# A change to a kernel

A Trainium2 kernel in raw Bass. Each change is traced through the code before it is run; then its result is given, and at the end why.

## The inputs

From the reference program:

~~~python
kernel_name = 'mk_prb_d1_jaxref_r4_49d362'
~~~

The reference program's inputs, by name, type and shape:

~~~text
L0_attn_x: float32 [4, 512, 512]
L0_attn_Win: float32 [2048, 512]
L0_attn_Wconv: float32 [1024, 1, 4]
L0_attn_bconv: float32 [1024]
L0_attn_Wx: float32 [160, 1024]
L0_attn_Wdt: float32 [1024, 128]
L0_attn_bdt: float32 [1024]
L0_attn_Wout: float32 [512, 1024]
L0_attn_A_log: float32 [1024, 16]
L0_attn_D: float32 [1024]
L0_ffn_w_gating: float32 [2, 512, 2048]
L0_ffn_w_linear: float32 [2048, 512]
~~~

## The kernel

This version passes the check below. Parts that the changes do not touch are left out, as marked.

~~~python
from contextlib import ExitStack
import concourse.bass as bass
from concourse import mybir
F32 = mybir.dt.float32
F32R = mybir.dt.float32r
BF16 = mybir.dt.bfloat16
FP8 = mybir.dt.float8e4
U8 = mybir.dt.uint8
ALU = mybir.AluOpType
ACT = mybir.ActivationFunctionType
P = 128
B, L, H = 4, 512, 512
DI, N, TAPS, R = 1024, 16, 4, 128
HID = 2048
T = B * L
HT = H // P
LT = L // P
KU = DI // P
# ... lines 19 to 21 left out
C_TAP, C_BCONV, C_BDT, C_D, NCOL = 0, 4, 5, 6, 7
CHUNK = 2048
CHUNKS = (2 * H // P * HID + HID // P * H) // CHUNK
CHUNKS_PER_B = CHUNKS // B
NS = 2
G = N // NS
G_AHEAD = G - 2
G_PER_B = G_AHEAD // (B - 1)
SLOTS = 4
# ... lines 31 to 50 stand in the diff
OUT_A_ADDED = {(5, 4): 0, (5, 15): 1, (6, 4): 2, (7, 4): 3}
LIN_COPIED = {(5, 15): 0, (6, 12): 1, (6, 15): 2, (7, 13): 3}
GELU_USED = (4, 4, 4, 4, 4)
BACK = 4
def build(nc, x, xT, win_hs, win_gate, wdt, wx, cols, alog, wffn, wout, outT):
    dram = [nc.dram_tensor(name, shape, dt, kind="Internal").ap() for name, shape, dt in (
        ("xnT_d", [B, P, HT * L], F32), ("xn8_d", [B, P, HT * L], U8), ("unit_d", [B * KU, P, 3 * L], F32),
        ("bc_d", [B, 2 * N, L], F32), ("w8_d", [CHUNKS, P, CHUNK], U8))]
    with ExitStack() as both:
        ident = both.enter_context(nc.sbuf_tensor("ident", [P, P], F32))
        neg_a = both.enter_context(nc.sbuf_tensor("neg_a", [P, KU, N], F32))
# ... lines 62 to 76 stand in the diff
        def ps(name, shape):
            return ctx.enter_context(nc.psum_tensor(name, shape, F32))
        def sem(name):
            return ctx.enter_context(nc.semaphore(name))
        x_rest = c_head
        stats = sb("stats", [P, LT, 6])
        moments = sb("moments", [P, LT, 2])
        vare, sd, rstd, newton = (sb(n, [P, LT]) for n in ("vare", "sd", "rstd", "newton"))
# ... lines 85 to 104 left out
        bc = sb("bc", [2 * N, L])
# ... lines 106 to 110 left out
        tp = [ps(f"tp{i}", [P, L]) for i in range(2)]
# ... lines 112 to 121 left out
        tp_ready, xnT_ready, xnT_stored = sem("tp_ready"), sem("xnT_ready"), sem("xnT_stored")
# ... lines 123 to 129 left out
        hsd_ready, hsd_stored = sem("hsd_ready"), [sem(f"hsd_stored{i}") for i in range(2)]
        ssm_copied, bc_stored = sem("ssm_copied"), sem("bc_stored")
        dt_mm, z_ready, exp_done, soft_ready = sem("dt_mm"), sem("z_ready"), sem("exp_done"), sem("soft_ready")
# ... lines 133 to 138 stand in the diff
            return tensor[bass.ds(n, 1), :, :].rearrange("o p n -> p (o n)")
        def run_batches(eng, body):
            with eng.Fori(0, B - 1) as b:
                body(b, False)
            body(B - 1, True)
        @block.sync
        def _(sp):
            def wait(semaphore, value):
                sp.wait_ge(semaphore, value)
                sp.sem_inc(waited, 1)
# ... lines 149 to 170 left out
            def body(b, last):
                def chunk(i):
                    c = b * CHUNKS_PER_B + i
                    wait(w8_ready, c + 1)
# ... lines 175 to 177 left out
                if last:
                    for i in range(2):
                        wait(hsd_stored[i], 16 * (B - 1) * (KU // 2) + 16)
                        wait(dt_du_stored[i], 16 * (B - 1) * (KU // DTS) + 16)
                    wait(win_split, KU)
                    wait(xn_used, B)
                wait(xnT_ready, b * HT + HT + 2)
                sp.dma_start(row(xnT_d, b), xnT[:, :, :].rearrange("p k l -> p (k l)")).then_inc(xnT_stored, 16)
                sp.dma_start(row(xn8_d, b), xn8[:, :, :].rearrange("p k l -> p (k l)")).then_inc(xn8_stored, 16)
                for k in range(KU):
                    if k % 3 == 0:
                        chunk(k // 3)
                    wait(hsd_ready, b * KU + k + 2)
                    sp.dma_start(row(unit_d, b * KU + k)[:, 2 * L:3 * L], hsd[:, k % 2, :]).then_inc(hsd_stored[k % 2], 16)
                    if last and k < G_AHEAD:
                        sp.dma_start(c_head[:, k * NS:(k + 1) * NS, :].rearrange("p n l -> p (n l)"),
                                     bc_d[0:1, N + k * NS:N + (k + 1) * NS, :].rearrange("o n l -> o (n l)").broadcast_to([P, NS * L])
                                     ).then_inc(c_loaded[k], 16)
                    elif last:
                        u = k - G_AHEAD
                        sp.dma_start(unit[:, u, :, :].rearrange("p w l -> p (w l)"), row(unit_d, u)).then_inc(unit_loaded[u], 16)
                wait(ssm_copied, b + 1)
                sp.dma_start(row(bc_d, b), bc[:, :]).then_inc(bc_stored, 16)
                if not last:
                    wait(bc_stored, 32)
                    first, states = b * (G_PER_B * NS), G_PER_B * NS
                    sp.dma_start(b_head[:, bass.ds(first, states), :].rearrange("p n l -> p (n l)"),
                                 bc_d[0:1, bass.ds(first, states), :].rearrange("o n l -> o (n l)").broadcast_to([P, states * L])
                                 ).then_inc(b_head_loaded, 16)
                for k in range(KU):
                    wait(du_ready, b * KU + k + 1 + KU)
# ... lines 209 to 211 left out
            for stored in (xnT_stored, xn8_stored, bc_stored):
                wait(stored, 16 * B + 16)
            wait(w8_stored, 16 * CHUNKS + 16)
            for stored in hsd_stored:
                wait(stored, 16 * B * (KU // 2) + 16)
            for stored in dt_du_stored:
                wait(stored, 16 * B * (KU // DTS) + 16)
        @block.gpsimd
        def _(pool):
            nc.gpsimd.memset(ident[:, :], 0.0).then_inc(ident_zero, 1)
# ... lines 222 to 230 left out
            def body(b, last):
# ... lines 232 to 235 left out
                for k in range(KU):
                    pool.wait_ge(dt_ready, b * KU + k + 1 + KU)
                    nc.gpsimd.tensor_tensor(dt_du[:, k % DTS, 1, :], dt_du[:, k % DTS, 0, :], hs[:, k, :], ALU.mult).then_inc(du_ready, 1)
            run_batches(pool, body)
        @block.vector
        def _(dve):
            LN_LINKS, CONV_LINKS = 7, TAPS - 2
            links = [0]
            def link(ins):
                links[0] += 1
                ins.then_inc(dve_done, 1)
                dve.wait_ge(dve_done, links[0])
            def statistics(x_tile):
                for t in range(LT):
                    ins = nc.vector.bn_stats(out=stats[:, t, :], in_=x_tile(t))
                link(ins)
                dve.sem_inc(waited, 1)
                for t in range(LT):
                    ins = nc.vector.bn_aggr(out=moments[:, t, :], in_=stats[:, t, :])
                link(ins)
                nc.vector.tensor_scalar(vare[:, :], moments[:, :, 1], EPS, None, ALU.add).then_inc(var_ready, 1)
            def normalise(b, x_tile):
# ... lines 258 to 263 left out
                for t in range(LT):
                    ins = nc.vector.tensor_scalar(xn[:, t, :], x_tile(t), moments[:, t, 0:1], rstd[:, t:t + 1],
                                                  ALU.subtract, ALU.mult)
                ins.then_inc(xn_ready, 1)
            def low_tiles(b, first, last):
                for h in range(first, last):
                    dve.wait_ge(xnT_ready, b * HT + h + 1 + 2)
                    nc.vector.tensor_tensor(xnT_lo[:, h, :], xnT[:, h, :], xnT_hi[:, h, :], ALU.subtract).then_inc(lo_ready, 1)
            dve.sem_inc(dt_ready, KU)
# ... lines 273 to 281 left out
            def convolve(b, k):
                dve.wait_ge(tap_ready, b * KU + k + 1)
                for back in range(1, TAPS):
                    ins = nc.vector.scalar_tensor_tensor(
# ... lines 286 to 290 left out
                ins.then_inc(conv_ready, 1)
            convolve(0, 0)
            dve.wait_ge(neg_a_ready, 1)
            nc.vector.tensor_scalar(neg_a[:, :, :], neg_a[:, :, :], -1.0, None, ALU.mult).then_inc(neg_a_ready, 1)
            dve.wait_ge(x_rest_loaded, 16 * (B - 1))
            def body(b, last):
# ... lines 297 to 299 left out
                for k in range(KU):
# ... lines 301 to 307 left out
                    if k in (1, 4, 7):
# ... lines 309 to 311 left out
                        dve.sem_inc(waited, 1)
# ... lines 313 to 316 left out
                def capped(k):
# ... lines 318 to 320 left out
                    nc.vector.tensor_scalar(soft[:, k % 3, :], z_bank[k % 3][:, :], cols_sb[:, k, C_BDT:C_BDT + 1], Z_CAP,
                                            ALU.add, ALU.min).then_inc(z_ready, 1)
# ... lines 323 to 326 left out
                for k in range(KU):
                    dve.wait_ge(soft_ready, b * KU + k + 1)
                    dve.wait_ge(dt_du_stored[k % DTS], b * (16 * KU // DTS) + 16 * (k // DTS) + 16)
                    nc.vector.scalar_tensor_tensor(
                        out=dt_du[:, k % DTS, 0, :], in0=z_bank[k % 3][:, :], scalar=cols_sb[:, k, C_BDT:C_BDT + 1],
                        in1=soft[:, k % 3, :], op0=ALU.add, op1=ALU.max).then_inc(dt_ready, 1)
# ... lines 333 to 338 left out
        def _(act):
            def copy_tiles(b, first, last):
                for h in range(first, last):
# ... lines 342 to 347 left out
                    nc.scalar.activation(xnT[:, h, :], tp[h % 2][:, :], ACT.Copy).then_inc(xnT_ready, 1)
# ... lines 349 to 351 left out
            act.sem_inc(xnT_ready, 2)
            act.sem_inc(ssm_summed, 2)
            act.sem_inc(du_ready, KU)
            act.sem_inc(hsd_ready, 1)
# ... lines 356 to 358 left out
            nc.scalar.activation(wx_hi[:, :, :], wx_sb, ACT.Copy).then_inc(wx_hi_ready, 1)
            def newest_tap(b, k):
# ... lines 361 to 363 left out
                nc.scalar.activation(conv[:, k % 2, :], proj[k % 3][:, :], ACT.Identity,
                                     bias=cols_sb[:, k, C_BCONV:C_BCONV + 1],
                                     scale=cols_sb[:, k, C_TAP + TAPS - 1:C_TAP + TAPS]).then_inc(tap_ready, 1)
            newest_tap(0, 0)
            act.wait_ge(alog_loaded, 16)
            nc.scalar.activation(neg_a[:, :, :], neg_a[:, :, :], ACT.Exp).then_inc(neg_a_ready, 1)
            def body(b, last):
# ... lines 371 to 376 left out
                def high_part(k):
                    act.wait_ge(hs_ready, b * KU + k + 1)
                    act.wait_ge(ssm_summed, b * KU + k + 1)
                    nc.scalar.activation(hs_hi[:, k % 2, :], hs[:, k, :], ACT.Copy).then_inc(hs_hi_ready, 1)
                def skip_term(k):
                    act.wait_ge(hs_ready, b * KU + k + 1)
                    act.wait_ge(hsd_stored[k % 2], b * (16 * KU // 2) + 16 * (k // 2) + 16)
                    nc.scalar.activation(hsd[:, k % 2, :], hs[:, k, :], ACT.Copy,
                                         scale=cols_sb[:, k, C_D:C_D + 1]).then_inc(hsd_ready, 1)
# ... lines 386 to 402 left out
                nc.scalar.activation(dtin[:, :], dt_ps[:, :], ACT.Copy)
                nc.scalar.activation(bc[:, :], bc_ps[0:2 * N, :], ACT.Copy).then_inc(ssm_copied, 1)
                nc.scalar.preload_act_table_set("natural_log_exp_and_others")
                if not last:
                    copy_tiles(b + 1, HT - 1, HT)
                skip_term(KU - 1)
                for k in range(KU):
                    act.wait_ge(z_ready, b * KU + k + 1)
                    nc.scalar.activation(soft[:, k % 3, :], soft[:, k % 3, :], ACT.Exp).then_inc(exp_done, 1)
                    act.wait_ge(exp_done, b * KU + k + 1)
# ... lines 413 to 418 stand in the diff
            def transposes(b, first, last):
                for h in range(first, last):
                    if h == 0:
                        pe.wait_ge(xn_ready, b + 1)
                    pe.wait_ge(xnT_ready, b * HT + h + 1)
                    for t in range(LT):
                        ins = nc.tensor.transpose(tp[h % 2][:, t * P:(t + 1) * P], xn[:, t, h * P:(h + 1) * P], ident[:, :])
                    ins.then_inc(tp_ready, 1)
            def products(bank, hi, lo, high, low, start, stop):
                nc.tensor.matmul(bank, hi, low, start=start, stop=False)
                nc.tensor.matmul(bank, lo, high, start=False, stop=False)
                return nc.tensor.matmul(bank, hi, high, start=False, stop=stop)
            def project(b, k):
                if k >= 3:
                    pe.wait_ge(conv_ready, b * KU + k - 2)
                if k == 0:
                    pe.wait_ge(xnT_ready, b * HT + HT + 2)
                    pe.wait_ge(lo_ready, b * HT + HT)
                pe.wait_ge(win_split, k + 1)
                for h in range(HT):
                    part = slice(h * P, (h + 1) * P)
                    ins = products(proj[k % 3][:, :], win_hi[:, k, part], win_lo[:, k, part], xnT_hi[:, h, :], xnT_lo[:, h, :],
                                   h == 0, h == HT - 1)
                    if k == 0 and h == 0:
                        ins.then_inc(xn_used, 1)
# ... lines 444 to 449 stand in the diff
            project(0, 1)
            pe.wait_ge(const_loaded, 32)
            pe.wait_ge(wx_split, 1)
            pe.wait_ge(wdt_loaded, 16)
            def body(b, last):
                def ssm_inputs(k):
# ... lines 456 to 460 left out
                    products(bc_ps[0:2 * N, :], wx_hi[:, k, R:], wx_lo[:, k, R:], high, low, k == 0, k == KU - 1
# ... lines 462 to 467 left out
                for k in range(2, KU):
                    project(b, k)
# ... lines 470 to 475 stand in the diff
                if not last:
                    transposes(b + 1, 2, 3)
                ssm_inputs(KU - 1)
                if not last:
                    transposes(b + 1, 3, 4)
                pe.wait_ge(ssm_copied, b + 1)
                for k in range(KU):
# ... lines 483 to 488 stand in the diff
    def group(first, name, h=0):
        for c in range(4):
            pieces[max(first + c, 0)].append((name, h, c))
    if k < FFN_UNITS:
        for i in range(2 * HIDS[k]):
            pieces[FFN[k] + i].append(("ffn", i, 0))
    if k < HT:
        group(OUT_B[k], "out_b", k)
# ... lines 497 to 502 stand in the diff
    order = []
    for k in range(KU):
        for pieces in pe_pieces(k):
            order += [(k, name, h) for name, h, c in pieces if c == 0]
    plan = {}
    for n, group in enumerate(order):
        twice = [(g, True, i) for i, g in enumerate(order)] + [(g, False, i) for i, g in enumerate(order[:n])]
        plan[group] = (n % BANKS, [(g, wrapped) for g, wrapped, i in reversed(twice) if i % BANKS == n % BANKS][:3])
# ... lines 511 to 517 stand in the diff
            return ctx.enter_context(nc.sbuf_tensor(name, shape, dt))
        def ps(name, shape):
            return ctx.enter_context(nc.psum_tensor(name, shape, F32))
        def sem(name):
            return ctx.enter_context(nc.semaphore(name))
        b_all = [b_head[:, g * NS:(g + 1) * NS, :] for g in range(G_AHEAD)]
        b_all += [sb(f"b_all{g}", [P, NS, L])[:, :, :] for g in range(G_AHEAD, G)]
        c_all = [c_head[:, g * NS:(g + 1) * NS, :] for g in range(G_AHEAD)]
        c_all += [sb(f"c_all{g}", [P, NS, L])[:, :, :] for g in range(G_AHEAD, G)]
# ... lines 527 to 535 left out
        dbu = sb("dbu", [P, DBUS, L])
        prod = sb("prod", [P, PRODS, L])
        hp = sb("hp", [P, HPS, L])
        gate_bf = sb("gate_bf", [P, MOST, L], BF16)
        up_bf = sb("up_bf", [P, MOST, L], BF16)
        act8 = sb("act8", [P, HID // P, L], U8)
        ffn_bf = sb("ffn_bf", [P, HT, L], BF16)
# ... lines 543 to 548 stand in the diff
        last_banks = [mm[0], mm[1], da[0], da[1]]
        wout_loaded, wlin_loaded = sem("wout_loaded"), sem("wlin_loaded")
        b_loaded = [sem(f"b_loaded{g}") for g in range(G)]
# ... lines 552 to 554 left out
        acc_loaded = [sem(f"acc_loaded{h}") for h in range(HT)]
        out_stored = [sem(f"out_stored{h}") for h in range(HT)]
        da_ready, dbu_ready, scanned = sem("da_ready"), sem("dbu_ready"), sem("scanned")
# ... lines 558 to 563 stand in the diff
        act_bf_ready, act8_ready = sem("act_bf_ready"), sem("act8_ready")
        lin_mm, lin_copied = sem("lin_mm"), sem("lin_copied")
        out_a_mm, out_a_added = sem("out_a_mm"), sem("out_a_added")
        out_b_mm, out_b_added = sem("out_b_mm"), sem("out_b_added")
        waited = sem("waited_b")
        block = ctx.enter_context(nc.Block())
        def ffn_groups(b, k):
            return b * (2 * HID // P) + 2 * sum(HIDS[:k])
        def wffn_loads(b, k):
            return b * (16 * sum(HIDS[k % 2::2])) + 16 * sum(HIDS[k % 2:k + 1:2])
        def bank_read(b, k, name, at):
            if name == "ffn":
                return ffn_copied, ffn_groups(b, k) + at + 1
            if name == "gate":
# ... lines 578 to 588 stand in the diff
            for k in range(HT):
                body(0, k, True)
            with eng.Fori(0, B - 1) as b:
# ... lines 592 to 595 left out
            for k in range(HT, KU):
                body(B - 1, k, False)
        def row(tensor, n):
            return tensor[bass.ds(n, 1), :, :].rearrange("o p n -> p (o n)")
        @block.sync
        def _(sp):
            def wait(semaphore, value):
                sp.wait_ge(semaphore, value)
                sp.sem_inc(waited, 1)
            def load_unit(u, slot):
                sp.dma_start(unit[:, slot, :, :].rearrange("p w l -> p (w l)"), row(unit_d, u)).then_inc(unit_loaded[slot], 16)
            def load_wgate(k):
                sp.dma_start(wgate[:, k % 2, :], win_gate[k]).then_inc(wgate_loaded[k % 2], 16)
            def load_states(b, g, all_, first, loaded):
                src = bc_d[bass.ds(b, 1), first + g * NS:first + (g + 1) * NS, :].rearrange("o n l -> o (n l)")
                sp.dma_start(all_[g][:, :, :].rearrange("p n l -> p (n l)"),
                             src.broadcast_to([P, NS * L])).then_inc(loaded[g], 16)
            def load_wffn(k):
                for j in range(HIDS[k]):
                    tile = sum(HIDS[:k]) + j
                    at = (k % 2 * MOST + j) * (CHUNK // 2)
# ... lines 617 to 625 left out
            def load_acc(b, h):
                sp.dma_start(acc[:, h, :], xT[h * P:(h + 1) * P, bass.ds(b * L, L)]).then_inc(acc_loaded[h], 16)
            def store_out(b, h):
                wait(out_b_added, b * HT + h + 1 + HT)
                sp.dma_start(outT[h * P:(h + 1) * P, bass.ds(b * L, L)], acc[:, h, :]).then_inc(out_stored[h], 16)
# ... lines 631 to 634 left out
            for g in range(G_AHEAD, G):
                load_states(0, g, b_all, 0, b_loaded)
                load_states(0, g, c_all, N, c_loaded)
# ... lines 638 to 641 left out
                load_acc(0, h)
            def loads(b, k, opening):
                u = b * KU + k
# ... lines 645 to 652 stand in the diff
                if k < FFN_UNITS - 1 and not (opening and k == 0):
                    wait(ffn_mm, ffn_groups(b, k))
                    load_wffn(k + 1)
                if k == FFN_UNITS:
                    wait(ffn_mm, ffn_groups(b, k))
                    load_wlin()
                    if not last_batch:
# ... lines 660 to 670 stand in the diff
                            load_wffn(0)
                            wait(gate_mm, u + 1)
                            load_xnT(b + 1)
            def outs(b, k):
                store_out(b - 1, k)
                wait(out_stored[k], b * 16)
# ... lines 677 to 679 left out
            with sp.Fori(0, B - 1) as b:
# ... lines 681 to 685 left out
            for k in range(HT, KU):
                loads(B - 1, k, False)
            for h in range(HT):
                store_out(B - 1, h)
            for h in range(HT):
# ... lines 691 to 699 stand in the diff
                first = opening and k == 0
                for n in range(N):
                    if n == GELU and 1 <= k <= FFN_UNITS:
                        act.wait_ge(ffn_copied, ffn_groups(b, k))
                        tiles = gate_bf[:, 0:HIDS[k - 1], :]
                        nc.scalar.activation(tiles, tiles, ACT.Gelu_apprx_tanh).then_inc(gelu_ready, 1)
                        nc.scalar.preload_act_table_set("natural_log_exp_and_others")
# ... lines 707 to 713 stand in the diff
                        nc.scalar.activation(sg[:, :], mm[plan[(before, "gate", 0)][0]][:, :], ACT.Silu).then_inc(sg_ready, 1)
# ... lines 715 to 725 stand in the diff
                        if at == 0 and not first:
                            act.wait_ge(act8_ready, b * FFN_UNITS + k)
                        act.wait_ge(ffn_mm, ffn_groups(b, k) + at + 1)
                        nc.scalar.activation((gate_bf, up_bf)[at % 2][:, at // 2, :], mm[plan[(k, "ffn", at)][0]][:, :],
                                             ACT.Copy).then_inc(ffn_copied, 1)
                    if (k, n) in LIN_COPIED:
                        h = LIN_COPIED[k, n]
                        act.wait_ge(lin_mm, b * HT + h + 1)
                        act.wait_ge(out_b_mm, b * HT + HT)
                        nc.scalar.activation(ffn_bf[:, h, :], mm[plan[(MADE["lin", h], "lin", h)][0]][:, :], ACT.Copy).then_inc(lin_copied, 1)
            run_units(act, body)
# ... lines 737 to 743 stand in the diff
                u = b * KU + k
# ... lines 745 to 779 stand in the diff
                nc.vector.tensor_tensor(y2[:, k, :], yT[k % 2][:, :], sg[:, :], ALU.mult).then_inc(y2_ready, 1)
            def add_first_half(b, h):
                dve.wait_ge(acc_loaded[h], b * 16 + 16)
                dve.wait_ge(out_a_mm, b * HT + h + 1)
                nc.vector.tensor_tensor(acc[:, h, :], mm[plan[(MADE["out_a", h], "out_a", h)][0]][:, :], acc[:, h, :],
                                        ALU.add).then_inc(out_a_added, 1)
            def add_second_half(b, h, bank):
                dve.wait_ge(out_b_mm, b * HT + h + 1 + HT)
                dve.wait_ge(out_a_added, b * HT + h + 1)
                nc.vector.tensor_tensor(acc[:, h, :], bank[:, :], acc[:, h, :], ALU.add).then_inc(out_b_added, 1)
            def body(b, k, opening):
                u = b * KU + k
# ... lines 792 to 806 stand in the diff
                    elif n == 0 and not opening:
                        times_c(b - 1, KU - 1, N - 1)
                    if k < HT and n == OUT_B_ADDED[k] and not opening:
                        add_second_half(b - 1, k, mm[plan[(k, "out_b", k)][0]])
                    if 1 <= k <= FFN_UNITS and n == GELU_USED[k - 1]:
                        tiles = gate_bf[:, 0:HIDS[k - 1], :]
                        dve.wait_ge(gelu_ready, b * FFN_UNITS + k)
                        nc.vector.tensor_tensor(tiles, tiles, up_bf[:, 0:HIDS[k - 1], :], ALU.mult).then_inc(act_bf_ready, 1)
                    if 1 <= k <= FFN_UNITS and n == GELU_USED[k - 1] + 1:
                        dve.wait_ge(act_bf_ready, b * FFN_UNITS + k)
                        dve.sem_inc(waited, 1)
# ... lines 818 to 829 left out
        def _(pe):
            def back(u, k):
                pe.wait_ge(y_t_ready, u + 1)
                for t in range(LT):
                    ins = nc.tensor.transpose(yT[k % 2][:, t * P:(t + 1) * P], y_t[:, t * P:(t + 1) * P], ident[:, :])
                ins.then_inc(back_mm, 1)
            def project_out(bank, h, c, first):
                return nc.tensor.matmul(bank[:, :], wout_sb[:, c, h * P:(h + 1) * P], y2[:, c, :],
                                        start=(c == first), stop=(c == KU // 2 - 1))
            def add_ffn(bank, b, h):
                pe.wait_ge(ident_bf_ready, 1)
                pe.wait_ge(lin_copied, b * HT + h + 1)
                return nc.tensor.matmul(bank[:, :], ident_bf[:, :], ffn_bf[:, h, :], start=False, stop=True)
            def take_bank(b, k, group, opening):
                bank, befores = plan[(k,) + group]
                for i, ((kb, name, at), wrapped) in enumerate(befores):
                    if not (opening and (wrapped or name == "out_b")) and not (i and name == "out_b"):
                        pe.wait_ge(*bank_read(b - 1 if wrapped else b, kb, name, at))
# ... lines 848 to 857 stand in the diff
                    if h == 0:
                        pe.wait_ge(wffn_loaded[k % 2], wffn_loads(b, k))
                        if k == 0:
                            pe.wait_ge(xn8_loaded, b * 16 + 16)
                    bank = take_bank(b, k, (name, h), opening)
                    pe.sem_inc(waited, 1)
                    for f in range(HT):
                        ins = nc.tensor.matmul(bank[:, :], wffn[:, k % 2, j, f, s, :].bitcast(FP8), xn8[:, f, :].bitcast(FP8),
                                               start=(f == 0), stop=(f == HT - 1))
                    ins.then_inc(ffn_mm, 1)
# ... lines 868 to 870 left out
                bank = group_bank[name]
                if name == "gate":
                    if c == 0:
                        pe.wait_ge(wgate_loaded[k % 2], unit_loads(b, k))
                        if k == 0:
                            pe.wait_ge(xnT_loaded, b * 16 + 16)
                    ins = nc.tensor.matmul(bank[:, :], wgate[:, k % 2, c * P:(c + 1) * P], xnT[:, c, :],
                                           start=(c == 0), stop=(c == 3))
                    done = gate_mm
                elif name == "lin":
                    if c == 0:
                        pe.wait_ge(wlin_loaded, b * 16 + 16)
                        pe.wait_ge(act8_ready, b * FFN_UNITS + FFN_UNITS)
                        pe.sem_inc(waited, 1)
                    for i in range(4 * c, 4 * c + 4):
                        ins = nc.tensor.matmul(bank[:, :], wlin[:, i, h * P:(h + 1) * P].bitcast(FP8), act8[:, i, :].bitcast(FP8),
                                               start=(i == 0), stop=(i == HID // P - 1))
                    done = lin_mm
                elif name == "out_a":
# ... lines 890 to 892 left out
                    ins = project_out(bank, h, c, 0)
                    done = out_a_mm
                else:
                    if c == 0:
                        pe.wait_ge(y2_ready, b * KU)
                    ins = project_out(bank, h, KU // 2 + c, KU // 2)
                    if c == 3:
                        ins = add_ffn(bank, b - 1, h)
                    done = out_b_mm
                if c == 3:
                    ins.then_inc(done, 1)
            def add_state(k, product, last):
                for t in range(LT):
                    ins = nc.tensor.matmul(yT[k % 2][:, t * P:(t + 1) * P], product[:, t * P:(t + 1) * P], ident[:, :],
                                           start=False, stop=last, is_transpose=True, skip_group_check=True)
                return ins
            def body(b, k, opening):
                u = b * KU + k
                first = opening and k == 0
                before, *after = pe_pieces(k)
                for piece in before:
                    beside(b, k, piece, opening)
# ... lines 915 to 938 stand in the diff
            def begin(h):
                for c in range(KU // 2, KU - 1):
                    project_out(last_banks[h], h, c, KU // 2)
            pe.wait_ge(y2_ready, B * KU - 1)
            pe.wait_ge(lin_copied, B * HT)
            pe.wait_ge(sg_ready, B * KU)
            pe.wait_ge(out_a_added, B * HT)
# ... lines 946 to 952 stand in the diff
            for h in range(HT):
                project_out(last_banks[h], h, KU - 1, KU // 2)
                add_ffn(last_banks[h], B - 1, h).then_inc(out_b_mm, 1)
def kernel(L0_attn_x, L0_attn_Win, L0_attn_Wconv, L0_attn_bconv, L0_attn_Wx, L0_attn_Wdt, L0_attn_bdt,
# ... lines 957 to 975 left out
    given = {
# ... lines 977 to 986 left out
~~~

## The check

Each version is built for the chip and then run in the instruction-level simulator with its race detector on. The run must end, and the outputs must be finite and agree with the reference within bounds. A version can fail by a data race, a semaphore race, a deadlock, NaN or inf, wrong values, a read of memory that it has not written, or a refusal by the build. The simulator fills memory that was never written with NaN and refuses most reads of bytes that still belong to an earlier tile. The race detector takes semaphore waits and drains, with what follows from them, as order. Queue order serves between TensorE's matmuls and transposes, except in the row-tile case below; on another engine it does not order a compute instruction's write after an earlier compute instruction's read, whatever the distance. It also counts as data races, when nothing orders them, two engines on one PSUM bank and 32-partition quadrant, reads included; two matmuls from different row tiles of one tiling mode into one bank and quadrant; and two Pool instructions in which different Q7 cores both read or both write the same 16 partitions, the cores being counted from each operand's start partition. A wait on an engine's compute instruction covers its earlier compute instructions. Most reads of SBUF or PSUM bytes last written under another tensor's name are refused, padding included.

## Change 1, to the kernel above

~~~diff
--- before.py
+++ after.py
@@ -31,20 +31,41 @@
 WINS = 4
 DTS = 4
 SWITCH, GATED, GELU = 6, 7, 2
-DBUS = 8
-POOLED = (0, 2, 5, 7, 10, 12)
-POOL_LAG, PE_LAG = 3, 4
-HPS = 6
-Y, M = len(POOLED), N - len(POOLED)
-OWN = tuple(n for n in range(N) if n not in POOLED)
-PRODS = 5
-ADDED = {n: [m for m in POOLED if min(m + PE_LAG, N - 1) == n] for n in range(N)}
+DBUS, PRODS, HPS, DECAYS, SCALED = 5, 4, 6, 2, 2
+POOL_LAG, PE_LAG, Z_AHEAD = 3, 4, 2
+LIGHT, HEAVY = (0, 2, 3, 5, 7, 8, 10, 12), (0, 1, 3, 4, 6, 7, 9, 10, 12)
+POOLED = (LIGHT, HEAVY, HEAVY, HEAVY, HEAVY, HEAVY, LIGHT, LIGHT)
+FEW, MANY = (5, 9, 13), (4, 6, 9, 11, 14)
+BY_SCALE = (MANY, FEW, FEW, FEW, FEW, (5, 8, 11, 14), MANY, MANY)
+def others(states):
+    return tuple(tuple(n for n in range(N) if n not in states[k]) for k in range(KU))
+class Ring:
+    def __init__(self, states, size):
+        self.states, self.size = states, size
+        self.order = [(k, n) for k in range(KU) for n in states[k]]
+        self.total = len(self.order)
+    def slot(self, k, n):
+        return self.order.index((k, n)) % self.size
+    def count(self, b, k, n):
+        return b * self.total + self.order.index((k, n)) + 1
+    def until(self, b, k, n=0):
+        return b * self.total + sum(at < (k, n) for at in self.order)
+    def before(self, k, n):
+        i = self.order.index((k, n))
+        if i >= self.size:
+            return self.order[i - self.size], False
+        return [at for at in self.order if self.slot(*at) == self.slot(k, n)][-1], True
+OWN, BY_POOL = others(POOLED), others(BY_SCALE)
+PROD, HP, DBU, SCALE = Ring(OWN, PRODS), Ring(POOLED, HPS), Ring(BY_POOL, DBUS), Ring(BY_SCALE, SCALED)
+DECAY = Ring(BY_SCALE, DECAYS)
+ADDED = [{n: [m for m in POOLED[k] if min(m + PE_LAG, N - 1) == n] for n in range(N)} for k in range(KU)]
 BANKS = 2
 HIDS = (3, 3, 3, 3, 4)
 FFN_UNITS, MOST = len(HIDS), max(HIDS)
 FFN, FFN_COPIED = (5, 5, 5, 5, 4), (10, 10, 10, 10, 8)
 OUT_B, OUT_B_ADDED = (11, -3, -3, -3), (15, 4, 4, 4)
 GATE = (12, 11, 11, 11, 12, 12, 12, 10)
+U_T_COPIED = 1
 OUT_A_LIN = {4: (), 5: (("out_a", 0, -3), ("lin", 0, 8), ("out_a", 1, 10)),
              6: (("out_a", 2, -3), ("lin", 1, 5), ("lin", 2, 9)), 7: (("out_a", 3, -3), ("lin", 3, 6))}
 MADE = {group[:2]: k for k in OUT_A_LIN for group in OUT_A_LIN[k]}
@@ -62,15 +83,16 @@
         b_head = both.enter_context(nc.sbuf_tensor("b_head", [P, G_AHEAD * NS, L], F32))
         c_head = both.enter_context(nc.sbuf_tensor("c_head", [P, G_AHEAD * NS, L], F32))
         unit = both.enter_context(nc.sbuf_tensor("unit", [P, 2, 3, L], F32))
+        bT_all = both.enter_context(nc.sbuf_tensor("bT_all", [P, B, LT, N], F32))
         b_head_loaded = both.enter_context(nc.semaphore("b_head_loaded"))
         c_loaded = [both.enter_context(nc.semaphore(f"c_loaded{g}")) for g in range(G)]
         unit_loaded = [both.enter_context(nc.semaphore(f"unit_loaded{i}")) for i in range(2)]
-        ahead = b_head, c_head, unit, b_head_loaded, c_loaded, unit_loaded
+        ahead = b_head, c_head, unit, bT_all, b_head_loaded, c_loaded, unit_loaded
         block_a(nc, x, win_hs, wx, wdt, cols, alog, wffn, ident, neg_a, ahead, dram)
         block_b(nc, xT, win_gate, wout, outT, ident, neg_a, ahead, dram)
 def block_a(nc, x, win_hs, wx, wdt, cols, alog, wffn, ident, neg_a, ahead, dram):
     xnT_d, xn8_d, unit_d, bc_d, w8_d = dram
-    b_head, c_head, unit, b_head_loaded, c_loaded, unit_loaded = ahead
+    b_head, c_head, unit, bT_all, b_head_loaded, c_loaded, unit_loaded = ahead
     with ExitStack() as ctx:
         def sb(name, shape, dt=F32):
             return ctx.enter_context(nc.sbuf_tensor(name, shape, dt))
@@ -133,6 +155,7 @@
         dt_ready, du_ready = sem("dt_ready"), sem("du_ready")
         dt_du_stored = [sem(f"dt_du_stored{i}") for i in range(DTS)]
         dve_done = sem("dve_done")
+        bT_mm, bT_copied = sem("bT_mm"), sem("bT_copied")
         waited = sem("waited")
         block = ctx.enter_context(nc.Block())
         def row(tensor, n):
@@ -413,6 +436,10 @@
                     nc.scalar.activation(soft[:, k % 3, :], soft[:, k % 3, :], ACT.Ln, bias=1.0).then_inc(soft_ready, 1)
                     if k == KU - 3 and not last:
                         newest_tap(b + 1, 0)
+                act.wait_ge(bT_mm, b + 1)
+                nc.scalar.activation(bT_all[:, b:b + 1, :, :] if last else bT_all[:, bass.ds(b, 1), :, :],
+                                     tp[0][:, 0:LT * 2 * N].rearrange("p (o t n) -> p o t n", o=1, t=LT)[:, :, :, 0:N],
+                                     ACT.Copy).then_inc(bT_copied, 1)
             run_batches(act, body)
         @block.tensor
         def _(pe):
@@ -444,6 +471,7 @@
                 ins.then_inc(proj_ready, 1)
             for stored in [xnT_stored, xn8_stored, bc_stored, w8_stored] + hsd_stored + dt_du_stored:
                 pe.sem_inc(stored, 16)
+            pe.sem_inc(bT_copied, 1)
             pe.wait_ge(ident_ready, 1)
             transposes(0, 0, HT)
             project(0, 0)
@@ -470,6 +498,7 @@
                     if k >= 3:
                         ssm_inputs(k - 3)
                 if not last:
+                    pe.wait_ge(bT_copied, b + 1)
                     transposes(b + 1, 0, 2)
                 ssm_inputs(KU - 3)
                 ssm_inputs(KU - 2)
@@ -483,6 +512,14 @@
                     project_dt(k)
                     if k in (2, 5) and not last:
                         project(b + 1, k // 3)
+                if not last:
+                    pe.wait_ge(xnT_ready, b * HT + HT + HT - 1 + 2)
+                else:
+                    pe.wait_ge(bT_copied, B)
+                pe.sem_inc(waited, 1)
+                for t in range(LT):
+                    ins = nc.tensor.transpose(tp[0][:, t * 2 * N:(t + 1) * 2 * N], bc[:, t * P:(t + 1) * P], ident[0:2 * N, 0:2 * N])
+                ins.then_inc(bT_mm, 1)
             run_batches(pe, body)
 def pe_pieces(k):
     pieces = [[] for _ in range(1 + N)]
@@ -497,6 +534,7 @@
     else:
         for name, h, first in OUT_A_LIN[k]:
             group(first, name, h)
+    pieces[GATE[k]].append(("u_T", 0, 0))
     group(GATE[k], "gate")
     return pieces
 def bank_plan():
@@ -511,7 +549,7 @@
     return plan
 def block_b(nc, xT, win_gate, wout, outT, ident, neg_a, ahead, dram):
     xnT_d, xn8_d, unit_d, bc_d, w8_d = dram
-    b_head, c_head, unit, b_head_loaded, c_loaded, unit_loaded = ahead
+    b_head, c_head, unit, bT_all, b_head_loaded, c_loaded, unit_loaded = ahead
     plan = bank_plan()
     with ExitStack() as ctx:
         def sb(name, shape, dt=F32):
@@ -543,6 +581,10 @@
         ident_bf = sb("ident_bf", [P, P], BF16)
         acc = sb("acc", [P, HT, L])
         y_t = sb("y_t", [P, L])
+        bT = sb("bT", [P, LT, N])
+        u_T = sb("u_T", [P, L])
+        scaled = sb("scaled", [P, SCALED, L])
+        decay = sb("decay", [P, DECAYS, L])
         da = [ps(f"da{i}", [P, L]) for i in range(SLOTS)]
         yT = [ps(f"yT{i}", [P, L]) for i in range(2)]
         mm = [ps(f"mm{i}", [P, L]) for i in range(BANKS)]
@@ -558,6 +600,8 @@
         prod_ready, prod_used = sem("prod_ready"), sem("prod_used")
         hp_ready, hp_used = sem("hp_ready"), sem("hp_used")
         ident_bf_ready = sem("ident_bf_ready")
+        bT_ready, u_T_mm, u_T_ready = sem("bT_ready"), sem("u_T_mm"), sem("u_T_ready")
+        scaled_ready, dbu_mm = sem("scaled_ready"), sem("dbu_mm")
         y_t_ready, back_mm, y2_ready = sem("y_t_ready"), sem("back_mm"), sem("y2_ready")
         gate_mm, sg_ready = sem("gate_mm"), sem("sg_ready")
         ffn_mm, ffn_copied, gelu_ready = sem("ffn_mm"), sem("ffn_copied"), sem("gelu_ready")
@@ -578,11 +622,19 @@
                 return sg_ready, b * KU + k + 1
             if name == "out_b":
                 return out_b_added, b * HT + k + 1
+            if name == "u_T":
+                return u_T_ready, b * KU + k + 2
             return {"lin": lin_copied, "out_a": out_a_added}[name], b * HT + at + 1
-        def state_left(u, n):
-            if n in POOLED:
-                return scanned, u * N + n + 1
-            return prod_ready, u * M + OWN.index(n) + 1
+        def state_left(b, k, n):
+            if n in POOLED[k]:
+                return scanned, (b * KU + k) * N + n + 1
+            return prod_ready, PROD.count(b, k, n)
+        def slot_left(ring, done, b, k, n):
+            (k, n), wrapped = ring.before(k, n)
+            return done, ring.count(b, k, n) + (0 if wrapped else ring.total)
+        def scanned_before(ring, b, k, n):
+            (k, n), wrapped = ring.before(k, n)
+            return scanned, (b * KU + k - (KU if wrapped else 0)) * N + n + 1
         def unit_loads(b, k):
             return b * (16 * KU // 2) + 16 * (k // 2) + 16
         def run_units(eng, body):
@@ -645,8 +697,8 @@
                 last_batch = isinstance(b, int) and not opening
                 if not (opening and k == 0) and not (last_batch and k == KU - 1):
                     wait(da_ready, u * N)
-                    wait(dbu_ready, u * N)
-                    wait(prod_used, u * M - M + 1 + PRODS)
+                    wait(dbu_ready, DBU.until(b, k))
+                    wait(prod_used, PROD.until(b, k) - len(OWN[k - 1]) + 1 + PROD.total)
                     load_unit(u + 1, (k + 1) % 2)
                     wait(gate_mm, u)
                     load_wgate((k + 1) % KU)
@@ -660,11 +712,10 @@
                         load_xn8(b + 1)
                 if k == KU - 1 and not last_batch:
                     for g in range(G):
-                        wait(dbu_ready, u * N + (g + 1) * NS)
+                        wait(dbu_ready, DBU.until(b, k, (g + 1) * NS))
                         load_states(b + 1, g, b_all, 0, b_loaded)
-                        own = sum(n < (g + 1) * NS for n in OWN)
-                        wait(prod_ready, u * M + own)
-                        wait(hp_ready, u * Y + (g + 1) * NS - own)
+                        wait(prod_ready, PROD.until(b, k, (g + 1) * NS))
+                        wait(hp_ready, HP.until(b, k, (g + 1) * NS))
                         load_states(b + 1, g, c_all, N, c_loaded)
                         if g == 5:
                             wait(lin_mm, b * HT + HT)
@@ -691,9 +742,17 @@
                 wait(out_stored[h], 16 * B)
         @block.scalar
         def _(act):
-            def sum_of(u, k):
-                act.wait_ge(hp_used, u * Y + Y + HPS)
+            def sum_of(b, k):
+                act.wait_ge(hp_used, HP.until(b, k + 1) + HP.total)
                 nc.scalar.activation(y_t[:, :], yT[k % 2][:, :], ACT.Copy).then_inc(y_t_ready, 1)
+            def scale_u(b, k, n, opening):
+                act.wait_ge(u_T_ready, b * KU + k + 1)
+                act.wait_ge(bT_ready, b + 1)
+                act.wait_ge(*slot_left(SCALE, dbu_mm, b, k, n))
+                for t in range(LT):
+                    ins = nc.scalar.activation(scaled[:, SCALE.slot(k, n), t * P:(t + 1) * P], u_T[:, t * P:(t + 1) * P], ACT.Copy,
+                                               scale=bT[:, t, n:n + 1])
+                ins.then_inc(scaled_ready, 1)
             def body(b, k, opening):
                 u = b * KU + k
                 before = (k - 1) % KU
@@ -707,7 +766,10 @@
                     if n == SWITCH and first:
                         nc.scalar.activation(ident_bf[:, :], ident[:, :], ACT.Copy).then_inc(ident_bf_ready, 1)
                     if n == SWITCH and not first:
-                        sum_of(u - 1, before)
+                        if k == 0:
+                            sum_of(b - 1, before)
+                        else:
+                            sum_of(b, before)
                         act.wait_ge(gate_mm, u)
                         if not (opening and k == 1):
                             act.wait_ge(y2_ready, u - 1)
@@ -715,11 +777,28 @@
                         nc.scalar.preload_act_table_set("natural_log_exp_and_others")
                     if n == 0:
                         act.wait_ge(unit_loaded[k % 2], unit_loads(b, k))
-                    if n >= SLOTS:
-                        act.wait_ge(*state_left(u, n - SLOTS))
-                    elif not first:
-                        act.wait_ge(*state_left(u - 1, n - SLOTS + N))
-                    nc.scalar.activation(da[n % SLOTS][:, :], unit[:, k % 2, 0, :], ACT.Exp,
+                    if n == U_T_COPIED:
+                        act.wait_ge(u_T_mm, u + 1)
+                        nc.scalar.activation(u_T[:, :], (yT[1] if first else mm[plan[(before, "u_T", 0)][0]])[:, :],
+                                             ACT.Copy).then_inc(u_T_ready, 1)
+                        if k == 0:
+                            nc.scalar.activation(bT[:, :, :].rearrange("p (o t) n -> p o t n", o=1),
+                                                 bT_all[:, 0:1, :, :] if opening else bT_all[:, bass.ds(b, 1), :, :],
+                                                 ACT.Copy).then_inc(bT_ready, 1)
+                    if n + Z_AHEAD in BY_SCALE[k]:
+                        scale_u(b, k, n + Z_AHEAD, opening)
+                    target = da[n % SLOTS][:, :]
+                    if n in BY_SCALE[k]:
+                        target = decay[:, DECAY.slot(k, n), :]
+                        if not (opening and DECAY.before(k, n)[1]):
+                            act.wait_ge(*scanned_before(DECAY, b, k, n))
+                    elif n >= SLOTS:
+                        act.wait_ge(*state_left(b, k, n - SLOTS))
+                    elif k > 0:
+                        act.wait_ge(*state_left(b, k - 1, n - SLOTS + N))
+                    elif not opening:
+                        act.wait_ge(*state_left(b - 1, KU - 1, n - SLOTS + N))
+                    nc.scalar.activation(target, unit[:, k % 2, 0, :], ACT.Exp,
                                          scale=neg_a[:, k, n:n + 1]).then_inc(da_ready, 1)
                     if k < FFN_UNITS and 0 <= n - FFN_COPIED[k] < 2 * HIDS[k]:
                         at = n - FFN_COPIED[k]
@@ -737,7 +816,7 @@
             act.wait_ge(gate_mm, B * KU)
             act.wait_ge(y2_ready, B * KU - 1)
             nc.scalar.activation(sg[:, :], mm[plan[(KU - 1, "gate", 0)][0]][:, :], ACT.Silu).then_inc(sg_ready, 1)
-            sum_of(B * KU - 1, KU - 1)
+            sum_of(B - 1, KU - 1)
         @block.gpsimd
         def _(pool):
             def body(b, k, opening):
@@ -745,35 +824,35 @@
                 for n in range(N):
                     if n == 0:
                         pool.wait_ge(unit_loaded[k % 2], unit_loads(b, k))
-                    if k == 0 and n % NS == 0:
-                        if n >= G_AHEAD * NS:
-                            pool.wait_ge(b_loaded[n // NS], b * 16 + 16)
-                        elif not opening:
-                            pool.wait_ge(b_loaded[n // NS], b * 16)
-                        elif n == 0:
-                            pool.wait_ge(b_head_loaded, 16 * (B - 1))
-                    if not (opening and k == 0 and n < DBUS):
-                        pool.wait_ge(scanned, u * N + n - DBUS + 1)
-                    nc.gpsimd.tensor_tensor(dbu[:, n % DBUS, :], unit[:, k % 2, 1, :], b_all[n // NS][:, n % NS, :], ALU.mult).then_inc(dbu_ready, 1)
+                    if n in BY_POOL[k]:
+                        if k == 0 and (n % NS == 0 or n - 1 not in BY_POOL[k]):
+                            if n >= G_AHEAD * NS:
+                                pool.wait_ge(b_loaded[n // NS], b * 16 + 16)
+                            elif not opening:
+                                pool.wait_ge(b_loaded[n // NS], b * 16)
+                            elif n == 0:
+                                pool.wait_ge(b_head_loaded, 16 * (B - 1))
+                        if not (opening and DBU.before(k, n)[1]):
+                            pool.wait_ge(*scanned_before(DBU, b, k, n))
+                        nc.gpsimd.tensor_tensor(dbu[:, DBU.slot(k, n), :], unit[:, k % 2, 1, :], b_all[n // NS][:, n % NS, :],
+                                                ALU.mult).then_inc(dbu_ready, 1)
                     m = n - POOL_LAG
-                    if m in POOLED:
-                        i = POOLED.index(m)
+                    if m in POOLED[k]:
+                        tile = hp[:, HP.slot(k, m), :]
                         pool.wait_ge(scanned, u * N + m + 1)
-                        if k == 0 and (m % NS == 0 or m - 1 not in POOLED):
+                        if k == 0 and (m % NS == 0 or m - 1 not in POOLED[k]):
                             pool.wait_ge(c_loaded[m // NS], b * 16 + 16)
-                        nc.gpsimd.tensor_tensor(hp[:, i % HPS, :], hp[:, i % HPS, :], c_all[m // NS][:, m % NS, :], ALU.mult).then_inc(hp_ready, 1)
+                        nc.gpsimd.tensor_tensor(tile, tile, c_all[m // NS][:, m % NS, :], ALU.mult).then_inc(hp_ready, 1)
             run_units(pool, body)
         @block.vector
         def _(dve):
             def times_c(b, k, n):
-                u = b * KU + k
-                r = OWN.index(n)
-                slot = (k * M + r) % PRODS
-                dve.wait_ge(scanned, u * N + n + 1)
-                dve.wait_ge(prod_used, u * M + r + 1)
-                if k == 0 and (n % NS == 0 or n - 1 not in OWN):
+                dve.wait_ge(scanned, (b * KU + k) * N + n + 1)
+                dve.wait_ge(*slot_left(PROD, prod_used, b, k, n))
+                if k == 0 and (n % NS == 0 or n - 1 not in OWN[k]):
                     dve.wait_ge(c_loaded[n // NS], b * 16 + 16)
-                nc.vector.tensor_tensor(prod[:, slot, :], da[n % SLOTS][:, :], c_all[n // NS][:, n % NS, :], ALU.mult).then_inc(prod_ready, 1)
+                nc.vector.tensor_tensor(prod[:, PROD.slot(k, n), :], da[n % SLOTS][:, :], c_all[n // NS][:, n % NS, :],
+                                        ALU.mult).then_inc(prod_ready, 1)
             def gated(u, k):
                 dve.wait_ge(back_mm, u + 1)
                 dve.wait_ge(sg_ready, u + 1)
@@ -792,15 +871,18 @@
                 first = opening and k == 0
                 for n in range(N):
                     dve.wait_ge(da_ready, u * N + n + 1)
-                    dve.wait_ge(dbu_ready, u * N + n + 1)
                     state = da[n % SLOTS][:, :]
-                    if n in POOLED:
-                        i = POOLED.index(n)
-                        dve.wait_ge(hp_used, u * Y + i + 1)
-                        state = hp[:, i % HPS, :]
-                    nc.vector.tensor_tensor_scan(state, da[n % SLOTS][:, :], dbu[:, n % DBUS, :], 0.0,
-                                                 ALU.mult, ALU.add).then_inc(scanned, 1)
-                    if n > 0 and n - 1 in OWN:
+                    given = state, dbu[:, DBU.slot(k, n), :] if n in BY_POOL[k] else None
+                    if n in BY_POOL[k]:
+                        dve.wait_ge(dbu_ready, DBU.count(b, k, n))
+                    else:
+                        dve.wait_ge(dbu_mm, SCALE.count(b, k, n) + SCALE.total)
+                        given = decay[:, DECAY.slot(k, n), :], state
+                    if n in POOLED[k]:
+                        dve.wait_ge(*slot_left(HP, hp_used, b, k, n))
+                        state = hp[:, HP.slot(k, n), :]
+                    nc.vector.tensor_tensor_scan(state, given[0], given[1], 0.0, ALU.mult, ALU.add).then_inc(scanned, 1)
+                    if n > 0 and n - 1 in OWN[k]:
                         times_c(b, k, n - 1)
                     elif n == 0 and k > 0:
                         times_c(b, k - 1, N - 1)
@@ -848,10 +930,31 @@
                     if name != "out_b" and not (opening and wrapped):
                         break
                 return mm[bank]
+            def turn_u(bank, slot):
+                for t in range(LT):
+                    ins = nc.tensor.transpose(bank[:, t * P:(t + 1) * P], unit[:, slot, 1, t * P:(t + 1) * P], ident[:, :])
+                ins.then_inc(u_T_mm, 1)
+            def turn_scaled(b, k, n):
+                pe.wait_ge(scaled_ready, SCALE.count(b, k, n))
+                pe.wait_ge(*state_left(b, k, n - SLOTS))
+                for t in range(LT):
+                    ins = nc.tensor.transpose(da[n % SLOTS][:, t * P:(t + 1) * P], scaled[:, SCALE.slot(k, n), t * P:(t + 1) * P],
+                                              ident[:, :])
+                ins.then_inc(dbu_mm, 1)
             group_bank = {}
             def beside(b, k, piece, opening):
                 name, h, c = piece
                 if name == "out_b" and opening:
+                    return
+                if name == "u_T":
+                    if isinstance(b, int) and b == B - 1 and k == KU - 1:
+                        return
+                    bank = take_bank(b, k, (name, h), opening)
+                    if k < KU - 1:
+                        pe.wait_ge(unit_loaded[(k + 1) % 2], unit_loads(b, k + 1))
+                    else:
+                        pe.wait_ge(unit_loaded[0], unit_loads(b + 1, 0))
+                    turn_u(bank, (k + 1) % 2)
                     return
                 if name == "ffn":
                     j, s = divmod(h, 2)
@@ -915,24 +1018,29 @@
                 pe.wait_ge(unit_loaded[k % 2], unit_loads(b, k))
                 if not (opening and k < 2):
                     pe.wait_ge(y2_ready, u - 1)
+                elif k == 1:
+                    pe.wait_ge(u_T_ready, 1)
                 for t in range(LT):
                     nc.tensor.matmul(yT[k % 2][:, t * P:(t + 1) * P], unit[:, k % 2, 2, t * P:(t + 1) * P], ident[:, :],
                                      start=(t == 0), stop=False, is_transpose=True, skip_group_check=True)
                 for n, pieces in enumerate(after):
-                    if n in OWN:
-                        r = OWN.index(n)
-                        pe.wait_ge(prod_ready, u * M + r + 1)
-                        add_state(k, prod[:, (k * M + r) % PRODS, :], False).then_inc(prod_used, 1)
-                    for m in ADDED[n]:
-                        i = POOLED.index(m)
-                        pe.wait_ge(hp_ready, u * Y + i + 1)
-                        add_state(k, hp[:, i % HPS, :], i == Y - 1).then_inc(hp_used, 1)
+                    if n in OWN[k]:
+                        pe.wait_ge(prod_ready, PROD.count(b, k, n))
+                        add_state(k, prod[:, PROD.slot(k, n), :], False).then_inc(prod_used, 1)
+                    for m in ADDED[k][n]:
+                        pe.wait_ge(hp_ready, HP.count(b, k, m))
+                        add_state(k, hp[:, HP.slot(k, m), :], m == POOLED[k][-1]).then_inc(hp_used, 1)
+                    if n + SLOTS in BY_SCALE[k]:
+                        turn_scaled(b, k, n + SLOTS)
                     if n == BACK and not first:
                         back(u - 1, (k - 1) % KU)
                     for piece in pieces:
                         beside(b, k, piece, opening)
-            pe.sem_inc(prod_used, PRODS)
-            pe.sem_inc(hp_used, HPS)
+            pe.sem_inc(prod_used, PROD.total)
+            pe.sem_inc(hp_used, HP.total)
+            pe.sem_inc(dbu_mm, SCALE.total)
+            pe.wait_ge(unit_loaded[0], 16)
+            turn_u(yT[1], 0)
             pe.sem_inc(out_b_mm, HT)
             pe.sem_inc(out_b_added, HT)
             run_units(pe, body)
@@ -946,7 +1054,7 @@
             begin(0)
             begin(1)
             back(B * KU - 1, KU - 1)
-            pe.wait_ge(prod_ready, B * KU * M)
+            pe.wait_ge(prod_ready, B * PROD.total)
             begin(2)
             begin(3)
             pe.wait_ge(y2_ready, B * KU)
~~~

### Trace

1. Hunks in order.
 - Constants: `DBUS, PRODS, HPS, DECAYS, SCALED = 5, 4, 6, 2, 2`, with per-unit tables POOLED and BY_SCALE. Class Ring, five rings, U_T_COPIED.
 - `bT_all` joins the shared tensors, and both blocks unpack it.
 - Block A: semaphores bT_mm and bT_copied, an ACT copy tp[0] to bT_all, a PE pre-increment, a wait before `transposes(b + 1, 0, 2)`, and four transposes of bc into tp[0].
 - `pe_pieces`: `pieces[GATE[k]].append(("u_T", 0, 0))` just before the gate group. This feeds `bank_plan`, so it touches mm[0] and mm[1].
 - Block B: bT, u_T, scaled, decay, five semaphores, a u_T reader in bank_read, and new wait helpers.
 - SP: wait counts by ring.
 - ACT: scale_u, u_T and bT copies, exponentials into decay. Pool: only BY_POOL states. DVE: the scan takes operands from either path. PE: turn_u, turn_scaled, ring slots.

2. Ring arithmetic. POOLED lengths are 8,9,9,9,9,9,8,8 = 69, so PROD has 59 entries; BY_SCALE lengths are 5,3,3,3,3,4,5,5 = 31, so DBU has 97. With SCALED = 2, entries 29 and 30 hold slots 1 and 0. The next batch's entry 0 finds (slot 0) entry 30 through `[-1], True`. `slot_left` gives count for a wrapped predecessor, since PE pre-adds `SCALE.total`, and count + total otherwise. In the opening, entry 0 waits for 31, which the pre-increment meets. The counts agree.

3. Space in block B. The removed rows are 3 of dbu and 1 of prod at 2 KiB each, 8 KiB. The additions are bT 256 B, u_T 2 KiB, scaled 4 KiB, decay 4 KiB, plus bT_all at 4·4·16·4 = 1 KiB. Net growth is about 3.25 KiB. The total cannot be formed from the printed lines. PSUM: da 4 + yT 2 + mm 2 = 8 banks, unchanged.

4. Block A, tp[0]. For a batch that is not last, PE waits for `b * HT + HT + HT - 1 + 2`. At b = 0 that is 9: two pre-increments, four tiles of batch 0 and tiles 0, 1, 2 of batch 1. Tile 2 is the last user of tp[0], so its copy is out. Before `transposes(b + 1, 0, 2)`, `pe.wait_ge(bT_copied, b + 1)`, with one pre-increment, asks for b copies, those of batches 0 to b-1. The read of bc follows `pe.wait_ge(ssm_copied, b + 1)`, and ACT rewrites bc only after its own wait on bT_mm. Shapes: in [32,128], identity [32,32], out [128,32], fp32. Nothing found here.

5. Does adding u_T leave the two mm banks usable? `bank_plan` lists groups by their c == 0 piece and gives group n bank `n % BANKS`, with BANKS = 2. Formerly gate shared its bank with the group two before it. Now u_T stands between, so gate shares a bank with the group immediately before u_T. That group must have finished issuing by the time gate starts.

6. Numbering the list.
 - k = 0: ffn 0..5 are n = 0..5, out_b 6, u_T 7, gate 8.
 - k = 1, 2, 3: out_b, six ffn, u_T, gate, nine each: 9..17, 18..26, 27..35.
 - k = 4: eight ffn, u_T, gate: 36..45.
 - k = 5: out_a 0 is 46, lin 0 is 47, out_a 1 is 48, u_T 49, gate 50.

7. The opening units k = 0..3. At k = 0, gate's nearest predecessor is out_b (n = 6), skipped by `opening and (wrapped or name == "out_b")`; the next is ffn 4, already issued. At k = 1 gate follows ffn 5, issued at piece 10 and copied by ACT at n = 15, while PE stands at piece 11, n = 10. PE has turned scaled states up to 14, and ACT at n = 15 needs state 11 of its slot. State 11 is by pool (FEW is 5, 9, 13), and its prod slot was last used four owned states back, which PE has added. This unit can proceed. k = 4 is similar: gate follows ffn 7, issued at piece 11.

8. Unit k = 5, batch 0, first trip of the device loop. `("out_a", 1, 10)` with `group(first, name, h)` puts out_a 1 in pieces 10, 11, 12, 13. GATE[5] = 12, so pieces[12] holds out_a c = 2, u_T, gate c = 0 in that order. out_a 1 is n = 48 and gate n = 50: both bank 0. So gate's first predecessor is `(5, "out_a", 1)`, not wrapped.
 What does take_bank wait for? `pe.wait_ge(*bank_read(...))` gives `out_a_added, b * HT + at + 1` = 2 at b = 0. Who makes it 2? `add_first_half(0, 1)`, at (5, 15), which first does `dve.wait_ge(out_a_mm, b * HT + h + 1)` = 2. out_a_mm reaches 2 only under `if c == 3: ins.then_inc(done, 1)`, the c = 3 piece of out_a 1, in pieces[13]. PE is held at pieces[12] and never issues it. PE waits on DVE, and DVE on a later PE instruction. The circle holds on any schedule.

9. The lines that call take_bank for gate (868 to 870) are left out; the printed `group_bank[name]` and the plan for gate show that the bank comes from there. Had it not waited, gate's start=True would fall into the bank of an open out_a accumulation. The Trainium skill's PSUM page says a second first_mm clears the first group's bits, so its next matmul overwrites the partial sum. The sharing itself cannot be escaped.

10. The same fault at k = 0 of a later batch: out_b in pieces 11..14, gate at piece 12, n = 6 and 8. The wait is out_b_added 4b + 1, with 4b there, while out_b's c = 3 lies in piece 14. This would be the second circle.

11. The remaining places, briefly. HPS stays 6: 69 entries wrap through `before`, and sum_of waits for `HP.until(b, k + 1) + HP.total`. The first u_T uses yT[1], and PE's `elif k == 1` wait on u_T_ready protects it. The DVE scan reads decay in SBUF and da in PSUM, one tensor input from PSUM, which is allowed. scale_u's [P,1] scale is written by the bT copy before `bT_ready`.

12. Weighing. The circle in step 8 lies on every schedule, in batch 0 at k = 5, and no earlier certain fault appeared. The expected outcome is a deadlock with PE at the gate's bank wait.

Verdict before the run: it deadlocks (chance of passing: 4 in 100).

### Result

The version deadlocked.

~~~text
DeadlockException: Deadlock detected!
simulate(): machine quiescent with 8 timeline(s) still parked — deadlock:
  Core 0: PE waits for DVE, DVE waits for PE.
  The program has branches, so an instruction said to be still to come may never run.
  Core 0: PE is stuck at I-8663 (EventSemaphore, just before kernel.py:980): out_a_added (Sem215) is 1 and must be >= 2. DVE I-5908 (TensorTensor, kernel.py:863) adds 1 on each pass of its loop, and DVE is stuck in that loop at I-6036; 7 more instructions would add to it.
  Core 0: DVE is stuck at I-6036 (TensorTensor, kernel.py:863): out_a_mm (Sem214) is 1 and must be >= 2. PE I-8490 (Matmult, kernel.py:919) adds 1 on each pass of its loop, and PE is stuck in that loop at I-8663; 7 more instructions would add to it.
  Core 0: PL is stuck at I-4667 (TensorTensor, kernel.py:845): scanned (Sem191) is 96 and must be >= 97. DVE I-5646 (TensorScalarPtr, kernel.py:884) adds 1 on each pass of its loop, and DVE is stuck in that loop at I-6036; 191 more instructions would add to it.
  Core 0: SP is stuck at I-2054 (EventSemaphore, just before kernel.py:660): gate_mm (Sem205) is 5 and must be >= 6. PE I-8467 (Matmult, kernel.py:980) adds 1 on each pass of its loop, and PE is stuck in that loop at I-8663; 11 more instructions would add to it.
  Core 0: ACT is stuck at I-3154 (Activation, kernel.py:801): prod_ready (Sem192) is 42 and must be >= 43. DVE I-5659 (TensorTensor, kernel.py:854) adds
~~~

## Trying a fix

Step 8 found it: PE's `out_a_added` 1, needing 2, is gate's bank wait at k = 5; DVE's `out_a_mm` 1, needing 2, awaits out_a 1's fourth piece. `u_T` leaves the mm rotation; the idle yT bank spares step 10's gate too. Its k = 7 placement needs ordering.

~~~diff
--- before.py
+++ after.py
@@ -535,5 +535,5 @@
         for name, h, first in OUT_A_LIN[k]:
             group(first, name, h)
-    pieces[GATE[k]].append(("u_T", 0, 0))
+    pieces[max(GATE[k], BY_SCALE[k][-1] - SLOTS + 1)].append(("u_T", 0, 0))
     group(GATE[k], "gate")
     return pieces
@@ -542,5 +542,5 @@
     for k in range(KU):
         for pieces in pe_pieces(k):
-            order += [(k, name, h) for name, h, c in pieces if c == 0]
+            order += [(k, name, h) for name, h, c in pieces if c == 0 and name != "u_T"]
     plan = {}
     for n, group in enumerate(order):
@@ -623,6 +623,4 @@
             if name == "out_b":
                 return out_b_added, b * HT + k + 1
-            if name == "u_T":
-                return u_T_ready, b * KU + k + 2
             return {"lin": lin_copied, "out_a": out_a_added}[name], b * HT + at + 1
         def state_left(b, k, n):
@@ -780,5 +778,5 @@
                     if n == U_T_COPIED:
                         act.wait_ge(u_T_mm, u + 1)
-                        nc.scalar.activation(u_T[:, :], (yT[1] if first else mm[plan[(before, "u_T", 0)][0]])[:, :],
+                        nc.scalar.activation(u_T[:, :], yT[1 if first else k % 2][:, :],
                                              ACT.Copy).then_inc(u_T_ready, 1)
                         if k == 0:
@@ -950,10 +948,13 @@
                     if isinstance(b, int) and b == B - 1 and k == KU - 1:
                         return
-                    bank = take_bank(b, k, (name, h), opening)
+                    if opening and k == 0:
+                        pe.wait_ge(u_T_ready, 1)
+                    else:
+                        pe.wait_ge(y2_ready, b * KU + k)
                     if k < KU - 1:
                         pe.wait_ge(unit_loaded[(k + 1) % 2], unit_loads(b, k + 1))
                     else:
                         pe.wait_ge(unit_loaded[0], unit_loads(b + 1, 0))
-                    turn_u(bank, (k + 1) % 2)
+                    turn_u(yT[(k + 1) % 2], (k + 1) % 2)
                     return
                 if name == "ffn":
@@ -1019,6 +1020,6 @@
                 if not (opening and k < 2):
                     pe.wait_ge(y2_ready, u - 1)
-                elif k == 1:
-                    pe.wait_ge(u_T_ready, 1)
+                if not first:
+                    pe.wait_ge(u_T_ready, u + 1)
                 for t in range(LT):
                     nc.tensor.matmul(yT[k % 2][:, t * P:(t + 1) * P], unit[:, k % 2, 2, t * P:(t + 1) * P], ident[:, :],
~~~

The mm plan returns to the one that passed, so neither gate shares with an open group. yT is refilled after `y2_ready` and reused after `u_T_ready`. At k = 7 the transpose now follows `turn_scaled` of state 14, ordering the next `u_T` and `bT` writes after that scaling's reads. No space is added. Remaining risks are left-out SP order, with PE now needing the next unit early, and a hidden race in the later batches. Chance of passing: 77 in 100.

The patched version passed the check.

The run confirms that the patched version passes; it was not run on a chip. The patch cures the fault by taking `u_T` out of the mm rotation. It gives up an overlap: the first matmul into yT of every unit but the opening one now waits for ACT's copy of `u_T` at n = 1. The later `u_T` piece at k = 7 was not tested alone, and the printed waits already order the writes it is meant for, so the code does not bear out the try's claim that this placement needs ordering. ACT's exponential at n = 0 of the next unit waits for the scan of state 12 of k = 7, and that scan waits for the `da_ready` of state 12, which ACT raises after `scale_u` of state 14. ACT's copies into `u_T` and `bT` at n = 1 come after that wait.

## Why change 1 failed

A group that waits for its bank must not be issued on the in-order PE before the last matmul of the group it waits for. The rule comes from the code's semaphore waits, and the message confirms it. Before the change, gate's bank partner in unit k = 5 was lin 0, whose last piece is 11, ahead of gate's piece 12. A chip would hang too: the Trainium skill's page on debugging hangs lists an unsatisfiable set of semaphore waits as a cause.

The trace in hindsight. Step 8 decided the trace's verdict, resting on the list in step 6; both recount correctly. Step 9 rested on left-out lines for the `take_bank` call; the result settles that gate does wait there. Step 3 could form no space total, and the build got through to simulation. Step 10's second circle follows from the code, but the first version stopped before reaching it. The patched version does not have it: with `u_T` out of the order, gate at k = 0 shares its bank with ffn 5, issued at piece 10. The risk that the forecast saw in the left-out SP lines did not show in the run.

To carry over. When a group is inserted into a round-robin bank order, recount which earlier group each later one now shares a bank with, and check that its last matmul is issued before the later group's wait on the same in-order engine.
